# A change to a kernel

A Trainium2 kernel in raw Bass. Each change is traced through the code before it is run; then its result is given, and at the end why.

## The inputs

The reference program's inputs, by name, type and shape:

~~~text
L0_attn_hidden_states: float32 [1, 2048, 128]
L0_attn_Wq: float32 [128, 128]
L0_attn_bq: float32 [128]
L0_attn_Wk: float32 [128, 128]
L0_attn_bk: float32 [128]
L0_attn_Wv: float32 [128, 128]
L0_attn_bv: float32 [128]
L0_attn_Wo: float32 [128, 128]
L0_attn_bo: float32 [128]
L0_attn_rel_W: float32 [3, 256]
L0_attn_rel_b: float32 [3]
L0_attn_logical_bias: float32 [16, 3]
L0_attn_gate_W: float32 [16, 128]
L0_attn_gate_b: float32 [16]
L0_ffn_Wqkv: float32 [6, 128, 3072]
L0_ffn_q_scale: float32 [6, 64]
L0_ffn_k_scale: float32 [6, 64]
L0_ffn_Wo: float32 [6, 1024, 128]
L0_ffn_ln_g: float32 [6, 128]
L0_ffn_ln_b: float32 [6, 128]
L0_ffn_W1: float32 [6, 128, 682]
L0_ffn_b1: float32 [6, 682]
L0_ffn_W2: float32 [6, 341, 128]
L0_ffn_b2: float32 [6, 128]
~~~

## The kernel

This version passes the check below. Parts that the changes do not touch are left out, as marked.

~~~python
from contextlib import ExitStack
import numpy as np
import concourse.bass as bass
from concourse import mybir
ALU = mybir.AluOpType
ACT = mybir.ActivationFunctionType
F32 = mybir.dt.float32
BF16 = mybir.dt.bfloat16
FP16 = mybir.dt.float16
AX = mybir.AxisListType
P = 128
S = 2048
D = 128
NB = S // P
H, HD = 16, 8
HH = H // 2
G = 16
NG = P // G
TERMS = ((0, 0), (0, 1), (0, 2), (1, 0), (1, 1), (2, 0))
GUARD_ROW = len(TERMS) * HD
# ... lines 21 to 23 left out
NT = LAYERS * NB
LH, LD = 16, 64
PAIRS = LH // 2
INNER = LH * LD
WIN = 32
NW = P // WIN
# ... lines 30 to 35 left out
def prepare(nc, io, keep):
    with ExitStack() as ctx:
        sb = lambda n, s, d=F32: ctx.enter_context(nc.sbuf_tensor(n, s, d))
        sem = lambda n: ctx.enter_context(nc.semaphore(n))
        x_in, kst, f, a_col = keep["x_res"], keep["kst"], keep["f"], keep["a_col"]
        ident, tmask, dmask = keep["ident"], keep["tmask"], keep["dmask"]
# ... lines 42 to 66 left out
        kpart = sb("kpart", [P, 3, S], BF16)
        qpart = sb("qpart", [P, 3, S], BF16)
# ... lines 69 to 72 left out
        ones = sb("ones", [3, S], BF16)
# ... lines 74 to 81 left out
        cast = sem("prep_cast")
        gate_x = sem("prep_gate_x")
        rs = sem("prep_rstd")
        picks = sem("prep_picks")
# ... lines 86 to 92 stand in the diff
        W_T, SMALL, XNT, TOK, K_P, F_P, Q_P, V_P, PICK = 0, 1, 2, 6, 7, 11, 19, 23, 27
        GROUPS = 31
# ... lines 95 to 97 left out
        block = ctx.enter_context(nc.Block())
        @block.vector
        def _(dve):
# ... lines 101 to 117 left out
            dve.tensor_copy(smallT[:], bank(SMALL)[:, 0:H + 6]).then_inc(ev_dve, 1)
# ... lines 119 to 164 left out
                dve.tensor_tensor(keep["v9"][:, 4 * c:4 * (c + 1), :, 0:HD],
                                  bank(V_P + c).rearrange("p (b h d) -> p b h d", b=4, h=H),
                                  bv_rows[:].rearrange("p (h d) -> p h d", h=H).unsqueeze(1).broadcast_to([P, 4, H, HD]),
                                  ALU.add).then_inc(ev_dve, 1)
# ... lines 169 to 185 left out
            dve.scalar_tensor_tensor(keep["coef"][:].rearrange("p g h -> p (g h)"), cpart[:, 1, :], tmask[:, 1:2], cfull[:],
                                     ALU.mult, ALU.add)
        @block.scalar
        def _(sc):
# ... lines 190 to 221 left out
        def _(pe):
            def bank(g):
                if g >= 8:
                    sem_, count = evicted[g - 8]
# ... lines 226 to 273 left out
        def _(g):
            g.memset(half[:], -0.5).then_inc(pool, 1)
            g.memset(ones[:], 1.0).then_inc(pool, 1)
            g.wait_ge(v, marks["var"])
            g.tensor_scalar(mv[:, :, 1], mv[:, :, 1], 1e-5, None, ALU.add).then_inc(pool, 1)
            g.wait_ge(pool, 3)
            g.tensor_tensor(rstd[:], mv[:, :, 1], half[:], ALU.pow).then_inc(rs, 1)
            g.wait_ge(row_ld, 16 * ROWS)
            g.wait_ge(v, marks["xn", 3])
            g.tensor_tensor(x_in[:], x_in[:], bo_rows[:].unsqueeze(1).broadcast_to([P, NB, D]), ALU.add).then_inc(bo_done, 1)
        @block.sync
        def _(sp):
# ... lines 286 to 289 left out
            for dst, src in ((ident[:], io["ident"]), (w_nat[:, 1, :], io["Wk"]), (gate_nat[:], io["gate_W"]),
                             (rel_nat[:], io["rel_W"].rearrange("k (a d) -> k a d", a=2))):
                sp.dma_start(dst, src).then_inc(w_ld, 16)
            count = 0
            for dst, src in (
                (rel_b_rows[:], rows(io["rel_b"])), (gate_b_rows[:], rows(io["gate_b"])),
                (lb_rows[:], rows(io["logical_bias"])), (bv_rows[:], rows(io["bv"])), (bo_rows[:], rows(io["bo"])),
                (tmask[:], io["tmask"]), (dmask[:], io["dmask"]),
            ):
# ... lines 299 to 340 stand in the diff
        prob = sb("prob", [P, 2, HH * P])
        colmax = sb("colmax", [P, 2, HH * P])
# ... lines 343 to 352 left out
        guardT = sb("guardT", [2 * 3 * HH // 2, P], BF16)
        outT = sb("outT", [P, 2, P])
# ... lines 355 to 363 stand in the diff
        a_done = sem("a_done")
        a_read = sem("a_read")
# ... lines 366 to 369 left out
        m_done = sem("m_done")
        m_read = sem("m_read")
# ... lines 372 to 380 stand in the diff
        x_first = sem("x_first")
        x_done = sem("x_done")
# ... lines 383 to 399 left out
        p_parts = io["p_parts"]
# ... lines 401 to 407 stand in the diff
            ev = {}
# ... lines 409 to 451 left out
        def _(pe):
# ... lines 453 to 542 left out
            pe.wait_ge(zero_o, 1)
# ... lines 544 to 549 stand in the diff
                relations(psS[:, slot_of("a", a - LEAD)], 0, ul, ja).then_inc(a_done, 1)
# ... lines 551 to 566 left out
        def _(act):
# ... lines 568 to 573 left out
            def clamp(n, q, r, par):
                act.wait_ge(own_done, n // 4 + 1)
                if not (isinstance(n, int) and n < 2):
                    act.wait_ge(x_first, n - 1) if early(n - 2) else act.wait_ge(x_done, n - 1 - FIRST)
                    act.wait_ge(e2_done, n - 1)
                act.activation(top[:, r], f[:, 1, quarter(q)], ACT.Relu, bias=own[:, par, 1:2]).then_inc(u_done, 1)
# ... lines 580 to 584 left out
            def pair_exp(n, r, par):
                act.wait_ge(x_first, n + 1) if early(n) else act.wait_ge(x_done, n + 1 - FIRST)
# ... lines 587 to 593 left out
            def guards(read, ul):
                act.wait_ge(m_read, read)
                par, half = (ul // 2) % 2, ul % 2
                for hp in range(2):
                    r = 64 * hp + GUARD_ROW
                    dst = qst[r:r + 3, par, HH // 2 * half:HH // 2 * (half + 1), :]
                    act.dma_start(dst, guardT[12 * hp:12 * (hp + 1), :]).then_inc(guard_dma, 16)
            def body(it, first=False, last=False):
                for st in range(4 * NB):
# ... lines 603 to 608 left out
                    if opens and o == 0:
                        clamp(n, q, r, par)
                    if closes and o == 2:
                        first_part(n - 1, 1 - r)
                    if opens and o == 2:
# ... lines 614 to 623 stand in the diff
            body(0, first=True)
# ... lines 625 to 628 left out
        def _(pool):
            def copy_own(blk, par):
                src = a_col[:, blk, :] if isinstance(blk, int) else a_col[:, bass.ds(blk, 1), :].rearrange("p a m -> p (a m)")
                if not (isinstance(blk, int) and blk < 2):
                    pool.wait_ge(re_done, (blk - 1) * 4)
                    take_waits(pool, pool_waits)
                pool.tensor_copy(own[:, par, :], src).then_inc(own_done, 1)
# ... lines 636 to 640 left out
            def total(n, r):
                pool.wait_ge(re_done, n + 1)
                pool.wait_ge(rr_done, 4 * n - 4)
                pool.tensor_tensor(tot[:, r], rel[:, r, 0], rel[:, r, 1], ALU.add).then_inc(s1_done, 1)
                pool.wait_ge(s1_done, n + 1 - FIRST)
                pool.wait_ge(e2_done, n + 1)
                pool.tensor_tensor(tot[:, r], tot[:, r], rec[:, r], ALU.add).then_inc(s_done, 1)
            def scaled(n, r):
                pool.wait_ge(rr_done, 4 * n + 4)
                pool.tensor_tensor(rel[:, r], rel[:, r], rec[:, r].unsqueeze(1).broadcast_to([P, 2, QW]), ALU.mult)\
                    .then_inc(pm_done, 1)
            def low_part(n, r):
                pool.wait_ge(hi_done, n + 1)
                pool.tensor_tensor(stage[:, r, :, 1, :], rel[:, r], stage[:, r, :, 0, :], ALU.subtract).then_inc(lo_done, 1)
            def diagonal(block_no, par):
                g0 = block_no * NG
                src = coef[:, g0:g0 + NG, :] if isinstance(g0, int) else coef[:, bass.ds(g0, NG), :]
# ... lines 658 to 668 stand in the diff
                    par = (k + EARLY) // 4 % 2
                    if closes:
                        scaled(n - 1, 1 - r)
                    if opens:
                        pair_args(n, q, r)
                    if closes:
# ... lines 675 to 680 stand in the diff
                        take_waits(pool, pool_waits)
# ... lines 682 to 704 stand in the diff
            body(7, last=True)
        @block.vector
        def _(dve):
            def a_max(a, st, ul, ja):
                dve.wait_ge(a_done, a + 1)
                src, dst = psS[:, slot_of("a", st)].rearrange("p a b -> p (a b)"), colmax[:, ul % 2, :]
                if ja == 0:
                    dve.tensor_copy(dst, src).then_inc(a_read, 1)
                else:
                    dve.wait_ge(a_read, a)
                    dve.tensor_tensor(dst, src, dst, ALU.max).then_inc(a_read, 1)
            def largest(n, q, r, par):
                dve.wait_ge(u_done, n + 1)
                dve.scalar_tensor_tensor(top[:, r], f[:, 0, quarter(q)], own[:, par, 0:1], top[:, r], ALU.add, ALU.max)\
                   .then_inc(top_done, 1)
            def recip(n, r, part):
                if part == 0:
                    dve.wait_ge(s_first, n + 1) if early(n) else dve.wait_ge(s_done, n + 1 - FIRST)
                cols = slice(P * part, P * (part + 1))
                dve.reciprocal(rec[:, r, cols], tot[:, r, cols]).then_inc(rr_done, 1)
            def first_args(n):
                dve.wait_ge(top_done, n + 1)
                if n >= 2:
                    dve.wait_ge(lo_done, n - 1)
                args_of(dve, n, n % 4, n % 2).then_inc(x_first, 1)
            def first_total(n):
                r = n % 2
                dve.wait_ge(re_done, n + 1)
                dve.tensor_tensor(tot[:, r], rel[:, r, 0], rel[:, r, 1], ALU.add).then_inc(s1_first, 1)
# ... lines 734 to 736 left out
            def read_m(kind, n, unit, chain):
# ... lines 738 to 742 left out
                if kind in ("max0", "max1"):
                    u = 1 if kind == "max1" else 0
                    dve.tensor_reduce(rmax[:, 4 * u:4 * u + 4], psM[:].rearrange("p (h j) -> p h j", h=4), AX.X,
                                      ALU.max).then_inc(m_read, 1)
                    if u:
                        dve.wait_ge(m_read, n + 1)
# ... lines 749 to 755 left out
                elif kind == "guard":
                    if not (isinstance(unit, int) and unit < 0):
                        dve.wait_ge(guard_dma, (unit + 1) * 16 * 2)
                    dve.tensor_copy(guardT[:], psM[0:3 * HH, 0:P]).then_inc(m_read, 1)
                elif kind == "out":
                    o = psM[:, 0:2 * P].rearrange("p (h r) -> p h r", r=32)
                    link(dve.reciprocal(rden[:], o[:, :, HD]))
                    half = read_m.half
                    dve.tensor_tensor(heads[:, D // 2 * half:D // 2 * (half + 1)].rearrange("p (h d) -> p h d", d=HD),
                                      o[:, :, 0:HD], rden[:].unsqueeze(2).broadcast_to([P, HH, HD]), ALU.mult)\
                        .then_inc(m_read, 1)
                elif kind == "heads":
# ... lines 768 to 781 stand in the diff
                    for s_, kd in unit_events(w, first, last).items():
# ... lines 783 to 790 left out
            def body(it, first=False, last=False):
                for st in range(4 * NB):
# ... lines 793 to 806 left out
                    if opens and o == 1:
                        largest(n, q, r, (k + EARLY) // 4 % 2)
                    if closes and o == 0:
                        recip(n - 1, 1 - r, 3)
# ... lines 811 to 826 stand in the diff
                        ul, ja = divmod(a, NB)
# ... lines 828 to 846 left out
        def _(sp):
            def queries(block_no, par):
                t0 = block_no * P
                for hp in range(2):
                    src = io["q_stack"].rearrange("r (pair hp) s -> hp r pair s", hp=2)[hp]
                    src = src[:, :, t0:t0 + P] if isinstance(t0, int) else src[:, :, bass.ds(t0, P)]
                    sp.dma_start(qst[64 * hp:64 * hp + GUARD_ROW, par], src).then_inc(q_dma[par], 16)
# ... lines 854 to 878 left out
            def body(it, first=False, last=False):
                for ul in range(4):
                    blk = it * 2 + ul // 2
                    if ul % 2 == 0 and not (first and ul == 0) and not (last and ul == 2):
                        sp.wait_ge(b_done, blk * (2 * NB))
# ... lines 884 to 889 left out
            def local_first():
                hd = LD // 2
                vec = lambda name, lo, n: io[name][0:1, lo:lo + n].rearrange("a f -> (a f)").partition_broadcast(P)
                sp.dma_start(shared["wq0"][:], io["Wqkv"][0, :, 0:INNER]).then_inc(shared["first_dma"], 16)
                sp.dma_start(shared["wk0"][:], io["Wqkv"][0, :, INNER:2 * INNER]).then_inc(shared["first_dma"], 16)
                sp.dma_start(shared["rope01"][:], io["rope"][:, 0:2, :]).then_inc(shared["first_dma"], 16)
                for i, name in enumerate(("q_scale", "k_scale")):
                    for o, lo, w in ((0, 0, LD), (LD, hd, hd), (LD + hd, 0, hd)):
                        sp.dma_start(shared["scale_rows"][:, 0, 2 * LD * i + o:2 * LD * i + o + w], vec(name, lo, w))\
                          .then_inc(shared["first_dma"], 16)
            def store(blk, read):
# ... lines 901 to 907 stand in the diff
                quarter_out(n, n % 4, n % 2, n // 4, n // 4)
# ... lines 909 to 911 left out
                body(it)
# ... lines 913 to 926 stand in the diff
def local_layers(nc, io, shared):
    with ExitStack() as ctx:
        sb = lambda n, s, d=F32: ctx.enter_context(nc.sbuf_tensor(n, s, d))
        sem = lambda n: ctx.enter_context(nc.semaphore(n))
        wqkv = [[shared["wq0"], shared["wk0"], sb("wv0", [P, INNER])], [sb(f"w{i}1", [P, INNER]) for i in "qkv"]]
# ... lines 932 to 935 left out
        b2_rows = sb("b2_rows", [P, 2, D])
# ... lines 937 to 945 stand in the diff
        sq = sb("sq", [P, INNER])
# ... lines 947 to 958 left out
        v2 = sb("v2", [P, 2, NW, 2, PAIRS, LD])
        mx = sb("mx", [P, LH])
        pr = sb("pr", [P, 2, PAIRS, 2, 2 * WIN])
# ... lines 962 to 964 left out
        ot = sb("ot", [P, INNER])
# ... lines 966 to 972 stand in the diff
        half1 = sb("half1", [P, LH])
        xn = sb("xn2", [P, D])
        xnT = sb("xnT2", [P, P])
        gl = sb("gl", [P, 3, P])
# ... lines 977 to 987 stand in the diff
            gelu_done g_done w2_done b2_done xmb_done x3_done v_ready tab_done out_dma""".split()
# ... lines 989 to 994 stand in the diff
        x1b_dma = [sem("x1b_dma0"), sem("x1b_dma1")]
        def load(sp, l, parts=(0, 1, 2)):
            par = l % 2
            vec = lambda name, lo, n: io[name][l:l + 1, lo:lo + n]
            rows = lambda name, lo, n: vec(name, lo, n).rearrange("a f -> (a f)").partition_broadcast(P)
            col = lambda name, lo, n: vec(name, lo, n).rearrange("a f -> f a")
# ... lines 1001 to 1018 left out
            if l == 0:
                sp.dma_start(*wqkv_part(2)).then_inc(v0_dma, 16)
                for dst, src in rest:
                    sp.dma_start(dst, src).then_inc(w0_dma, 16)
# ... lines 1023 to 1046 left out
        LAST = NT - NB
        def has(n):
            return 0 <= n < NT
        with nc.Block() as block:
            @block.tensor
            def _(pe):
# ... lines 1053 to 1067 left out
                for s in STEPS:
# ... lines 1069 to 1150 left out
                    if has(n):
# ... lines 1152 to 1156 left out
                        for i in range(PAIRS):
                            for w in range(NW):
                                last = pe.matmul(o[WIN * w:WIN * (w + 1), P * i:P * (i + 1)], prT[:, i, WIN * w:WIN * (w + 1)],
                                                 v2[:, par, w, :, i, :], start=True, stop=True, skip_group_check=True)
                        last.then_inc(m["pv2_done"], 1)
                    n = s + 1
                    if has(n):
# ... lines 1164 to 1170 stand in the diff
            @block.scalar
            def _(act):
                def copy(dst, src, ready):
                    act.activation(dst, src, ACT.Copy).then_inc(m[ready], 1)
                act.dma_start(mask32[:], io["mask"]).then_inc(m["mask_dma"], 16)
                act.dma_start(rope[:], io["rope"][:, 2:NB, :]).then_inc(rope_dma, 16)
                for s in STEPS:
                    n = s - 1
                    if has(n):
# ... lines 1180 to 1183 left out
                        else:
                            act.wait_ge(m["zero_kT"], 3)
# ... lines 1186 to 1190 left out
                    if has(n):
                        act.wait_ge(m["tq_done"], n + 1)
                        if n > 0:
                            act.wait_ge(m["ssqk_done"], n)
                        act.activation(sq[:], flat[slot["Q", n]], ACT.Square).then_inc(m["sqq_done"], 1)
# ... lines 1196 to 1260 left out
                    if has(n):
                        act.wait_ge(m["xT_done"], n + 1)
                        if n == 0:
                            act.wait_ge(m["zero_kT"], 2)
# ... lines 1265 to 1267 left out
                        carry = zeros[high, :] if n % NB == NB - 1 else psA[high, P - 1:P]
                        act.activation(xsT[high, (n + 1) % 3, 0:1], carry, ACT.Copy).then_inc(m["xT_ready"], 1)
# ... lines 1270 to 1276 stand in the diff
                        pool.wait_ge(m["k_added"], n + 1)
                        pool.wait_ge(m["rn_done"], n + 1)
                        if n > 0:
                            pool.wait_ge(m["kT_done"], n)
                        pool.tensor_tensor(kn[:].rearrange("p (h d) -> p h d", d=LD), k1[:].rearrange("p (h d) -> p h d", d=LD),
                                           rn[:, n % 2, 1, :].unsqueeze(2).broadcast_to([P, LH, LD]), ALU.mult).then_inc(m["kn_done"], 1)
# ... lines 1283 to 1293 left out
                    if has(n):
                        pool.wait_ge(m["tq_done"], n + 1)
                        pool.tensor_tensor(q1[:, n % 2, :], q1[:, n % 2, :], q2[:], ALU.add).then_inc(m["q_added"], 1)
                    n = s + 1
                    if has(n):
# ... lines 1299 to 1301 left out
                        if n > 1:
                            pool.wait_ge(m["tk_done"], n - 1)
                        pool.tensor_tensor(tab[:, n % 2].rearrange("p a b -> p (a b)"),
# ... lines 1305 to 1312 stand in the diff
                        pool.tensor_tensor(k1[:], k1[:], k2[:], ALU.add).then_inc(m["k_added"], 1)
                    if has(n):
                        x = ssq[:].rearrange("p a h -> p (a h)")
                        pool.wait_ge(m["ssqk_done"], n + 1)
# ... lines 1317 to 1329 stand in the diff
                        if n > 0:
                            pool.wait_ge(m["xn_done"], n)
                        pool.tensor_tensor(rstd[:], var[:], half1[:, 0:1], ALU.pow).then_inc(m["rstd_done"], 1)
                    n = s - 6
                    if has(n):
# ... lines 1335 to 1339 left out
                        if n >= LAST:
                            last.then_inc(m["b2_done"], 1)
                            pool.wait_ge(m["b2_done"], n - LAST + 1)
                            pool.wait_ge(x1b_dma[n % 2], ((n - LAST) // 2 + 1) * 16)
# ... lines 1344 to 1346 left out
                    if has(n):
                        x, y, t = ssq[:].rearrange("p a h -> p (a h)"), rn[:, n % 2].rearrange("p a h -> p (a h)"), newton[:]
                        pool.wait_ge(m["root_done"], n + 1)
                        pool.tensor_tensor(t, x, y, ALU.mult).then_inc(m["newton_done"], 1)
                        pool.wait_ge(m["newton_done"], 3 * n + 1)
                        pool.tensor_tensor(t, t, y, ALU.mult).then_inc(m["newton_done"], 1)
                        pool.wait_ge(m["newton_done"], 3 * n + 2)
                        pool.tensor_scalar(t, t, -0.5, 1.5, ALU.mult, ALU.add).then_inc(m["newton_done"], 1)
                        pool.wait_ge(m["newton_done"], 3 * n + 3)
                        pool.tensor_tensor(y, y, t, ALU.mult).then_inc(m["rn_done"], 1)
            @block.vector
            def _(dve):
                def rotate(n, i, q, o1, o2, done):
# ... lines 1360 to 1362 left out
                    tb = lambda row, lo, hi: tab[:, n % 2, row, lo:hi].unsqueeze(1).broadcast_to([P, LH, hi - lo])
                    hd = LD // 2
# ... lines 1365 to 1389 stand in the diff
                        scores = flat[slot["S", n]].rearrange("p (h k) -> p h k", k=2 * WIN)
                        if n > 1:
                            dve.wait_ge(m["pT_done"], n - 1)
                        p = pr[:, n % 2].rearrange("p i a k -> p (i a) k")
                        if n == 0:
                            dve.wait_ge(m["mask_dma"], 16)
                        allowed = mask32[:, 0 if n % NB == 0 else 1, :].unsqueeze(1).broadcast_to([P, LH, 2 * WIN])
                        dve.tensor_tensor(p, scores, allowed, ALU.add).then_inc(m["masked_done"], 1)
# ... lines 1398 to 1402 left out
                    if has(n):
                        dve.wait_ge(m["q_done"], n + 1)
# ... lines 1405 to 1409 left out
                        rotate(n, 0, flat[slot["Q", n]], q1[:, n % 2, :], q2[:], "tq_done")
                    if has(n):
                        dve.wait_ge(m["k_done"], n + 1)
                        if n > 0:
                            dve.wait_ge(m["kn_done"], n)
                        rotate(n, 1, flat[slot["K", n]], k1[:], k2[:], "tk_done")
# ... lines 1416 to 1423 stand in the diff
                        dve.wait_ge(m["sqq_done"], n + 1)
                        if n > 0:
                            dve.wait_ge(m["rn_done"], n)
                        dve.tensor_reduce(ssq[:, 0, :], sq[:].rearrange("p (h d) -> p h d", d=LD), AX.X, ALU.add)\
# ... lines 1428 to 1437 left out
                    if has(n):
                        dve.wait_ge(m["sqk_done"], n + 1)
# ... lines 1440 to 1475 left out
                    if has(n):
# ... lines 1477 to 1480 left out
                        dve.tensor_tensor(ot[:].rearrange("p (h d) -> p h d", d=LD),
                                          flat[slot["O", n]].rearrange("p (h d) -> p h d", d=LD),
                                          rden[:].unsqueeze(2).broadcast_to([P, LH, LD]), ALU.mult).then_inc(m["o_ready"], 1)
                    n = s - 5
                    if has(n):
# ... lines 1486 to 1488 left out
                        for i, (lo, r) in enumerate(FC):
                            last = dve.scalar_tensor_tensor(gT[0:r, i, :], R[slot["h", n]][0:r, 0, P * i:P * (i + 1)],
                                                            b1_cols[0:r, n // NB % 2, i:i + 1], gl[0:r, i, :], ALU.add, ALU.mult)
# ... lines 1492 to 1497 stand in the diff
                for s in range(-1, NT + 7):
                    n = s - 4
                    if has(n):
# ... lines 1501 to 1504 left out
                        done = xs_f_dma[n % 2]
                        sp.dma_start(xs_f[:, n % 2, 0:D // 2], xm[:, b + 1, 0:D // 2]).then_inc(done, 16)
                        sp.dma_start(xs_f[1:P, n % 2, D // 2:D], xm[0:P - 1, b + 1, D // 2:D]).then_inc(done, 16)
                        sp.dma_start(xs_f[0:1, n % 2, D // 2:D], xm[P - 1:P, b, D // 2:D]).then_inc(done, 16)
# ... lines 1509 to 1516 stand in the diff
                        sp.wait_ge(m["x3_done"], n + 1)
                        sp.dma_start(out_rows[:, n % NB, :], xa[:, n % NB, :]).then_inc(m["out_dma"], 16)
                    n = s
                    if has(n):
                        par = n % 2
                        sp.wait_ge(m["v_ready"], n + 1)
                        if n == 0:
                            sp.wait_ge(m["zero_v"], 2)
# ... lines 1525 to 1567 left out
    first = banned | ((np.arange(P) < WIN)[:, None] & (key < 0)[None])
    return {"rope": np.ascontiguousarray(rope),
            "mask": np.stack([np.where(b, f(-1e25), f(0)) for b in (first, banned)], 1).astype(f)}
def program(nc, x, wq, bq, wk, bk, wv, bv, wo, bo, rel_w, rel_b, logical_bias, gate_w, gate_b,
            wqkv, q_scale, k_scale, wo2, ln_g, ln_b, w1, b1, w2, b2, ident, tmask, dmask, rope, mask, out):
    io = {
# ... lines 1574 to 1576 left out
        "W2": w2, "b2": b2, "ident": ident, "tmask": tmask, "dmask": dmask, "rope": rope, "mask": mask, "out": out,
        "q_stack": nc.dram_tensor("q_stack", [GUARD_ROW, H, S], BF16, kind="Internal").ap(),
        "k_parts": nc.dram_tensor("k_parts", [3, HD, H, S], BF16, kind="Internal").ap(),
        "p_parts": nc.dram_tensor("p_parts", [2, 2, 2, P, S], FP16, kind="Internal").ap(),
        "x1": nc.dram_tensor("x1", [S, D], F32, kind="Internal").ap(),
# ... lines 1582 to 1589 stand in the diff
            global_attention(nc, ctx, io, shared)
        local_layers(nc, io, shared)
# ... lines 1592 to 1610 left out
~~~

## The check

Each version is built for the chip and then run in the instruction-level simulator with its race detector on. The run must end, and the outputs must be finite and agree with the reference within bounds. A version can fail by a data race, a semaphore race, a deadlock, NaN or inf, wrong values, a read of memory that it has not written, or a refusal by the build. The simulator fills memory that was never written with NaN and refuses most reads of bytes that still belong to an earlier tile. The race detector takes semaphore waits and drains, with what follows from them, as order. Queue order serves between TensorE's matmuls and transposes, except in the row-tile case below; on another engine it does not order a compute instruction's write after an earlier compute instruction's read, whatever the distance. It also counts as data races, when nothing orders them, two engines on one PSUM bank and 32-partition quadrant, reads included; two matmuls from different row tiles of one tiling mode into one bank and quadrant; and two Pool instructions in which different Q7 cores both read or both write the same 16 partitions, the cores being counted from each operand's start partition. A wait on an engine's compute instruction covers its earlier compute instructions. Most reads of SBUF or PSUM bytes last written under another tensor's name are refused, padding included.

## Change 1, to the kernel above

~~~diff
--- before.py
+++ after.py
@@ -86,7 +86,8 @@
         pool = sem("prep_pool")
         bo_done = sem("prep_bo")
         k_out = sem("prep_k_out")
-        stacks = sem("prep_stacks")
+        q_out = sem("prep_q_out")
+        stacks = keep["stacks"]
         marks = {}
         paired = lambda ap: ap.rearrange("p (half pair hp) -> p half hp pair", half=2, hp=2)
         by_parity = lambda ap: ap.rearrange("p (half hp pair) -> p half hp pair", half=2, hp=2)
@@ -299,42 +300,47 @@
                 sp.dma_start(dst, src).then_inc(row_ld, 16)
                 count += 1
             assert count == ROWS
-            count = 0
             sp.wait_ge(pool, 2)
             for hp in range(2):
                 r = 64 * hp + GUARD_ROW
-                sp.dma_start(kst[r:r + 3], ones[:].unsqueeze(1).broadcast_to([3, H // 2, S])).then_inc(stacks, 16)
-                count += 1
-            sp.wait_ge(cast, 1)
-            sp.dma_start(io["k_parts"][0].rearrange("d h s -> h d s"), kpart[:, 0, :]).then_inc(k_out, 16)
-            sp.wait_ge(cast, 2)
-            sp.dma_start(io["k_parts"][1].rearrange("d h s -> h d s"), kpart[:, 1, :]).then_inc(k_out, 16)
-            sp.wait_ge(v, marks["k_low"])
-            sp.dma_start(io["k_parts"][2].rearrange("d h s -> h d s"), kpart[:, 2, :]).then_inc(k_out, 16)
-            sp.wait_ge(k_out, 16 * 3)
-            for pairs in range(2):
+                sp.dma_start(kst[r:r + 3], ones[:].unsqueeze(1).broadcast_to([3, H // 2, S])).then_inc(stacks[0], 16)
+            def keys_out(part):
+                sp.dma_start(io["k_parts"][part].rearrange("d h s -> h d s"), kpart[:, part, :]).then_inc(k_out, 16)
+            def queries_out(t):
+                dst = io["q_stack"][HD * t:HD * (t + 1)].rearrange("d h s -> h d s")
+                sp.dma_start(dst, qpart[:, TERMS[t][0], :]).then_inc(q_out, 16)
+            def keys_in(pairs):
                 pr = slice(H // 4 * pairs, H // 4 * (pairs + 1))
                 for t, parts in ((0, 3), (3, 2), (5, 1)):
                     for hp in range(2):
                         r = 64 * hp + HD * t
                         src = io["k_parts"][0:parts].rearrange("b d (pair hp) s -> hp (b d) pair s", hp=2)[hp]
-                        sp.dma_start(kst[r:r + HD * parts, pr, :], src[:, pr, :]).then_inc(stacks, 16)
-                        count += 1
-                if pairs == 0:
-                    sp.wait_ge(cast, 4)
-                    sp.wait_ge(v, marks["q_low"])
-                    for t, (qa, _) in enumerate(TERMS):
-                        dst = io["q_stack"][HD * t:HD * (t + 1)].rearrange("d h s -> h d s")
-                        sp.dma_start(dst, qpart[:, qa, :]).then_inc(stacks, 16)
-                        count += 1
-            sp.wait_ge(stacks, 16 * count)
+                        sp.dma_start(kst[r:r + HD * parts, pr, :], src[:, pr, :]).then_inc(stacks[pairs], 16)
+            sp.wait_ge(cast, 1)
+            keys_out(0)
+            sp.wait_ge(cast, 2)
+            keys_out(1)
+            sp.wait_ge(v, marks["k_low"])
+            keys_out(2)
+            sp.wait_ge(cast, 3)
+            for t in range(3):
+                queries_out(t)
+            sp.wait_ge(k_out, 16 * 3)
+            keys_in(0)
+            sp.wait_ge(cast, 4)
+            queries_out(3)
+            queries_out(4)
+            sp.wait_ge(v, marks["q_low"])
+            queries_out(5)
+            keys_in(1)
+            sp.wait_ge(q_out, 16 * len(TERMS))
 ROWS = 7
 WEIGHTS = 9
 def attention(nc, io, keep, shared):
     with ExitStack() as ctx:
         sb = lambda n, s, d=F32: ctx.enter_context(nc.sbuf_tensor(n, s, d))
         sem = lambda n: ctx.enter_context(nc.semaphore(n))
-        kst, qst, v9, coef = keep["kst"], keep["qst"], keep["v9"], keep["coef"]
+        kst, qst, v9, coef, stacks = keep["kst"], keep["qst"], keep["v9"], keep["coef"], keep["stacks"]
         f, a_col, x_res, woT, ident, dmask = keep["f"], keep["a_col"], keep["x_res"], keep["woT"], keep["ident"], keep["dmask"]
         pst = sb("pst", [P, 2, NG, S], FP16)
         diag = sb("diag", [P, 2, NG, H, G], BF16)
@@ -355,9 +361,7 @@
         rden = sb("rden", [P, HH])
         heads = sb("heads", [P, D])
         headsT = sb("headsT", [P, D])
-        mv16, rs16, x1_dma = keep["mv16"], keep["rs16"], keep["x1_dma"]
-        bn1 = sb("bn1", [P, 6])
-        minus_half = sb("minus_half", [P, 1])
+        x1 = sb("x1_sb", [P, D])
         psS = ctx.enter_context(nc.psum_tensor("psS", [P, 3, 2, 512], F32))
         psO = ctx.enter_context(nc.psum_tensor("psO", [P, 512], F32))
         psM = ctx.enter_context(nc.psum_tensor("psM", [P, 512], F32))
@@ -372,9 +376,7 @@
         dch = sem("att_dve_chain")
         guard_in = sem("guard_in")
         guard_dma = sem("guard_dma")
-        ln_st = sem("ln_st")
-        ln_done = sem("ln_done")
-        ln_root = sem("ln_root")
+        x1_dma = sem("x1_dma")
         own_done = sem("own_done")
         u_done = sem("u_done")
         top_done = sem("top_done")
@@ -401,7 +403,7 @@
         QD = 2
         PO = 1
         PI = 8
-        FIRST = 3
+        FIRST = 4
         EARLY = 7
         LAG = 3
         def unit_events(ul, first, last):
@@ -544,6 +546,10 @@
             held = tiles(True, False)
             for a in range(LEAD):
                 ul, ja = divmod(a, NB)
+                if a == 0:
+                    pe.wait_ge(stacks[0], 16 * (2 + 6))
+                if a == NB:
+                    pe.wait_ge(stacks[1], 16 * 6)
                 wait_a(ul, ja, 0)
                 wait_slot(0, held["a", a - LEAD])
                 queries_keys(psS[:, slot_of("a", a - LEAD)], 0, ul, ja, GUARD_ROW)
@@ -614,10 +620,13 @@
                         third(n, r)
                     if opens and o == 3:
                         pair_exp(n, r, par)
+            clamp(0, 0, 0, 0)
+            clamp(1, 1, 1, 0)
             for n in range(EARLY):
-                clamp(n, n % 4, n % 2, n // 4)
                 third(n, n % 2)
                 pair_exp(n, n % 2, n // 4)
+                if n + 2 < EARLY:
+                    clamp(n + 2, (n + 2) % 4, n % 2, (n + 2) // 4)
                 if n >= 1:
                     first_part(n - 1, (n - 1) % 2)
             guards(3, 0)
@@ -658,11 +667,6 @@
                 pool.tensor_tensor(diag[:, par].rearrange("p g h i -> p (g h) i"),
                                    src.rearrange("p g h -> p (g h)").unsqueeze(2).broadcast_to([P, NG * H, G]),
                                    dmask[:].unsqueeze(1).broadcast_to([P, NG * H, G]), ALU.mult).then_inc(diag_done, 1)
-            def root(blk):
-                pool.wait_ge(ln_done, blk + 1)
-                pool.tensor_scalar(mv16[:, blk, 1:2], mv16[:, blk, 1:2], 1e-5, None, ALU.add).then_inc(ln_root, 1)
-                pool.wait_ge(ln_root, 2 * blk + 2)
-                pool.tensor_tensor(rs16[:, blk:blk + 1], mv16[:, blk, 1:2], minus_half[:], ALU.pow).then_inc(ln_root, 1)
             def body(it, first=False, last=False):
                 for k in range(8):
                     _, _, n, q, r, opens, closes = windows(it, 8 * k, last)
@@ -675,6 +679,8 @@
                         low_part(n - 1, 1 - r)
                     if opens:
                         total(n, r)
+                    if first and k == 0:
+                        diagonal(1, 1)
                     if k % 4 == 0 and not (first and k == 0) and not (last and k == 4):
                         blk = it * 2 + k // 4
                         pool.wait_ge(b_done, blk * (2 * NB))
@@ -682,23 +688,18 @@
                         diagonal(blk + 1, (k // 4 + 1) % 2)
                     if k % 4 == 0 and not last:
                         copy_own(it * 2 + 2 + k // 4, k // 4 % 2)
-                    if k % 4 == 1 and not (first and k == 1):
-                        root(it * 2 + k // 4 - 1)
-            pool.memset(minus_half[:], -0.5).then_inc(ln_root, 1)
             copy_own(0, 0)
             copy_own(1, 1)
             diagonal(0, 0)
             for n in range(EARLY):
+                if n >= 1:
+                    scaled(n - 1, (n - 1) % 2)
                 if n >= FIRST:
                     pair_args(n, n % 4, n % 2)
                 if n >= 1:
-                    scaled(n - 1, (n - 1) % 2)
+                    low_part(n - 1, (n - 1) % 2)
                 if n >= FIRST:
                     total(n, n % 2)
-                if n >= 1:
-                    low_part(n - 1, (n - 1) % 2)
-                if n == 2:
-                    diagonal(1, 1)
             body(0, first=True)
             for it in range(1, 7):
                 body(it)
@@ -768,14 +769,10 @@
                     dve.tensor_copy(headsT[:], psM[:, 0:P]).then_inc(m_read, 1)
                 else:
                     blk = (unit - 1) // 2
-                    dve.tensor_tensor(x_res[:, blk, :], psM[:, 0:D], x_res[:, blk, :], ALU.add).then_inc(m_read, 1)
-                    if blk < NB - 1:
-                        dve.wait_ge(m_read, n + 1)
-                        if blk > 0:
-                            dve.wait_ge(ln_done, blk)
-                        dve.bn_stats(bn1[:], x_res[:, blk, :]).then_inc(ln_st, 1)
-                        dve.wait_ge(ln_st, blk + 1)
-                        dve.bn_aggr(mv16[:, blk, :], bn1[:]).then_inc(ln_done, 1)
+                    xr = x_res[:, blk, :] if isinstance(blk, int) else x_res[:, bass.ds(blk, 1), :].rearrange("p a d -> p (a d)")
+                    if not (isinstance(blk, int) and blk == 0):
+                        dve.wait_ge(x1_dma, blk * 16)
+                    dve.tensor_tensor(x1[:], psM[:, 0:D], xr, ALU.add).then_inc(m_read, 1)
             def chain_before(it, ul, step, first, last):
                 n = 5 if first else it * 24 + 4
                 for w in range(ul + 1):
@@ -811,16 +808,21 @@
                     if opens and o >= 5:
                         recip(n, r, o - 5)
             dve.memset(psO[:], 0.0).then_inc(zero_o, 1)
+            largest(0, 0, 0, 0)
+            first_args(0)
+            largest(1, 1, 1, 0)
             for n in range(LEAD // 4 + LAG):
-                if n < EARLY:
-                    largest(n, n % 4, n % 2, n // 4)
-                if n < FIRST:
+                if 1 <= n < FIRST:
                     first_args(n)
-                for part in range(4):
-                    if 1 <= n and (n < EARLY or n == EARLY and part < 3):
-                        recip(n - 1, (n - 1) % 2, part)
                 if n < FIRST:
                     first_total(n)
+                for part in range(4):
+                    if n < FIRST:
+                        recip(n, n % 2, part)
+                    elif FIRST < n and (n < EARLY or n == EARLY and part < 3):
+                        recip(n - 1, (n - 1) % 2, part)
+                if n + 2 < EARLY:
+                    largest(n + 2, (n + 2) % 4, n % 2, (n + 2) // 4)
                 for part in range(4):
                     a = 4 * (n - LAG) + part
                     if 0 <= a < LEAD:
@@ -901,7 +903,8 @@
                 sp.wait_ge(m_read, read)
                 take_waits(sp, sp_waits)
                 dst = io["x1"].rearrange("(b p) d -> p b d", p=P)
-                sp.dma_start(dst[:, blk, :], x_res[:, blk, :]).then_inc(x1_dma, 16)
+                dst = dst[:, blk, :] if isinstance(blk, int) else dst[:, bass.ds(blk, 1), :].rearrange("p a d -> p (a d)")
+                sp.dma_start(dst, x1[:]).then_inc(x1_dma, 16)
             queries(0, 0)
             queries(1, 1)
             for n in range(EARLY - 1):
@@ -913,14 +916,15 @@
             local_first()
             body(7, last=True)
             store(NB - 1, 20 * 7 + 20 - 3 + 3)
+            sp.wait_ge(x1_dma, 16 * NB)
 def global_attention(nc, ctx, io, shared):
     sb = lambda n, s, d=F32: ctx.enter_context(nc.sbuf_tensor(n, s, d))
     keep = {
-        "x_res": shared["xm"][:, 1:NB + 1, :], "ident": shared["ident"], "mv16": shared["mv16"], "rs16": shared["rs16"],
-        "x1_dma": shared["x1_dma"], "tmask": sb("tmask", [P, 2]),
+        "x_res": sb("x_res", [P, NB, D]), "ident": shared["ident"], "tmask": sb("tmask", [P, 2]),
         "dmask": sb("dmask", [P, G]), "kst": sb("kst", [P, H // 2, S], BF16), "qst": sb("qst", [P, 2, H // 2, P], BF16),
         "v9": sb("v9", [P, NB, H, HD + 1]), "coef": sb("coef", [P, P, H], BF16), "f": sb("f", [P, 2, S]),
         "a_col": sb("a_col", [P, NB, 2]), "woT": sb("woT", [P, D]),
+        "stacks": [ctx.enter_context(nc.semaphore(f"stacks{i}")) for i in range(2)],
     }
     prepare(nc, io, keep)
     attention(nc, io, keep, shared)
@@ -937,9 +941,10 @@
         ln_cols = sb("ln_cols", [P, 2, 2])
         scale_rows, rope01, first_dma = shared["scale_rows"], shared["rope01"], shared["first_dma"]
         xa = sb("xa", [P, NB, D])
-        xm, ident, mv16, rs16, x1_dma = (shared[n] for n in ("xm", "ident", "mv16", "rs16", "x1_dma"))
+        xm = sb("xm", [P, NB + 1, D])
         rope = sb("rope", [P, NB - 2, 4 * LD])
         mask32 = sb("mask32", [P, 2, 2 * WIN])
+        ident = shared["ident"]
         xsT = sb("xsT", [P, 3, P])
         zeros = sb("zeros", [P, 1])
         tab = sb("tab", [P, 2, 4, LD])
@@ -966,7 +971,6 @@
         otT = sb("otT", [P, PAIRS, P])
         xs_f = sb("xs_f", [P, 2, D])
         bn = sb("bn2", [P, 6])
-        bn15 = sb("bn15", [P, 6])
         mv = sb("mv2", [P, 2])
         var = sb("var", [P, 1])
         rstd = sb("rstd2", [P, 1])
@@ -977,11 +981,14 @@
         gT = sb("gT", [P, 3, P])
         xmb = sb("xmb", [P, D])
         x1b = sb("x1b", [P, 2, D])
+        bn16 = sb("bn16", [P, NB, 6])
+        mv16 = sb("mv16", [P, NB, 2])
+        rs16 = sb("rs16", [P, NB])
         R = [ctx.enter_context(nc.psum_tensor(f"R{i}", [P, 2, 512], F32)) for i in range(3)]
         flat = [r[:].rearrange("p a b -> p (a b)") for r in R]
         psA = ctx.enter_context(nc.psum_tensor("psA", [P, 512], F32))
         psB = ctx.enter_context(nc.psum_tensor("psB", [P, 512], F32))
-        names = """mask_dma masks_ready xa_ready zero_kT zero_v ln15 w_dma xT_done xT_ready q_done k_done v_done sqq_done sqk_done tq_done tk_done
+        names = """mask_dma xa_ready zero_kT zero_v moments roots w_dma xT_done xT_ready q_done k_done v_done sqq_done sqk_done tq_done tk_done
             ssqq_done ssqk_done clamp_done log_done root_done newton_done rn_done q_added k_added kn_done qT_done kT_done qT_ready
             kT_ready s_done masked_done mx_done sub_done scaled_done exp_done sum_done rden_done pT_done pT_ready pv2_done o_ready
             oT_done oT_ready wo_done x2_done st_done lnv_done eps_done rstd_done xn_done xnT_done xnT_ready h_done
@@ -989,6 +996,7 @@
         m = {n: sem(n) for n in names}
         v0_dma = sem("v0_dma")
         w0_dma = sem("w0_dma")
+        xm_dma = [sem(f"xm_dma{i}") for i in range(2)]
         rope_dma = sem("rope_dma")
         v2_dma = [sem("v2_dma0"), sem("v2_dma1")]
         xs_f_dma = [sem("xs_f_dma0"), sem("xs_f_dma1")]
@@ -1164,7 +1172,7 @@
                         if n >= NB:
                             pe.wait_ge(m["x3_done"], n - NB + 1)
                         else:
-                            pe.wait_ge(m["xa_ready"], n + 1)
+                            pe.wait_ge(m["xa_ready"], min(n, 2) + 1)
                         if n > 4:
                             pe.wait_ge(m["x2_done"], n - 4)
                         pe.transpose(psA[:, 0:P], xa[:, n % NB, :], ident[:]).then_inc(m["xT_done"], 1)
@@ -1270,7 +1278,14 @@
                     act.preload_act_table_set("natural_log_exp_and_others")
             @block.gpsimd
             def _(pool):
-                pool.memset(half1[:], -0.5).then_inc(m["ln15"], 1)
+                def roots(lo, hi, done):
+                    pool.wait_ge(m["moments"], done + 1)
+                    pool.tensor_scalar(mv16[:, lo:hi, 1], mv16[:, lo:hi, 1], 1e-5, None, ALU.add).then_inc(m["roots"], 1)
+                    pool.wait_ge(m["roots"], done + 1)
+                    pool.tensor_tensor(rs16[:, lo:hi], mv16[:, lo:hi, 1], half1[:, 0:hi - lo], ALU.pow).then_inc(m["roots"], 1)
+                pool.memset(half1[:], -0.5).then_inc(m["roots"], 1)
+                pool.memset(v2[:, 0], 0.0).then_inc(m["zero_v"], 1)
+                roots(0, 2, 1)
                 for s in STEPS:
                     n = s - 1
                     if has(n):
@@ -1305,8 +1320,9 @@
                                            rope01[:, n % NB, :] if n % NB < 2 else rope[:, n % NB - 2, :],
                                            scale_rows[:, n // NB % 2, :], ALU.mult).then_inc(m["tab_done"], 1)
                         if n == 0:
+                            roots(2, NB, 3)
                             pool.memset(vs[:, 1, :], 0.0).then_inc(m["zero_v"], 1)
-                            pool.memset(v2[:], 0.0).then_inc(m["zero_v"], 1)
+                            pool.memset(v2[:, 1], 0.0).then_inc(m["zero_v"], 1)
                     n = s
                     if has(n):
                         pool.wait_ge(m["tk_done"], n + 1)
@@ -1317,13 +1333,6 @@
                         pool.tensor_scalar(x, x, 1e-24, None, ALU.max).then_inc(m["clamp_done"], 1)
                     n = s - 4
                     if has(n):
-                        if n == 0:
-                            pool.wait_ge(m["ln15"], 3)
-                            pool.tensor_scalar(mv16[:, NB - 1, 1:2], mv16[:, NB - 1, 1:2], 1e-5, None, ALU.add)\
-                                .then_inc(m["ln15"], 1)
-                            pool.wait_ge(m["ln15"], 4)
-                            pool.tensor_tensor(rs16[:, NB - 1:NB], mv16[:, NB - 1, 1:2], half1[:, 0:1], ALU.pow)\
-                                .then_inc(m["ln15"], 1)
                         pool.wait_ge(m["lnv_done"], n + 1)
                         pool.tensor_scalar(var[:], mv[:, 1:2], 1e-5, None, ALU.add).then_inc(m["eps_done"], 1)
                         pool.wait_ge(m["eps_done"], n + 1)
@@ -1365,25 +1374,29 @@
                     dve.tensor_tensor(o1, q, tb(2 * i, 0, LD), ALU.mult)
                     dve.tensor_tensor(o2[:, :, 0:hd], q[:, :, hd:LD], tb(2 * i + 1, 0, hd), ALU.mult)
                     dve.tensor_tensor(o2[:, :, hd:LD], q[:, :, 0:hd], tb(2 * i + 1, hd, LD), ALU.mult).then_inc(m[done], 1)
-                def normed(b):
-                    dve.tensor_scalar(xa[:, b, :], xm[:, b + 1, :], mv16[:, b, 0:1], rs16[:, b:b + 1], ALU.subtract, ALU.mult)\
-                       .then_inc(m["xa_ready"], 1)
+                def moments(lo, hi, done):
+                    dve.wait_ge(xm_dma[0 if lo == 0 else 1], 16)
+                    for b in range(lo, hi):
+                        last = dve.bn_stats(bn16[:, b, :], xm[:, b + 1, :])
+                    last.then_inc(m["moments"], 1)
+                    dve.wait_ge(m["moments"], done + 1)
+                    for b in range(lo, hi):
+                        last = dve.bn_aggr(mv16[:, b, :], bn16[:, b, :])
+                    last.then_inc(m["moments"], 1)
                 dve.memset(xsT[:], 0.0).then_inc(m["zero_kT"], 1)
                 dve.memset(zeros[:], 0.0).then_inc(m["zero_kT"], 1)
-                normed(0)
-                normed(1)
                 dve.memset(xm[:, 0, :], 0.0)
                 dve.memset(kT[:], 0.0).then_inc(m["zero_kT"], 1)
+                moments(0, 2, 0)
+                dve.wait_ge(m["roots"], 3)
+                for b in range(2):
+                    dve.tensor_scalar(xa[:, b, :], xm[:, b + 1, :], mv16[:, b, 0:1], rs16[:, b:b + 1], ALU.subtract, ALU.mult)                       .then_inc(m["xa_ready"], 1)
+                moments(2, NB, 2)
+                dve.wait_ge(m["roots"], 5)
+                for b in range(2, NB):
+                    last = dve.tensor_scalar(xa[:, b, :], xm[:, b + 1, :], mv16[:, b, 0:1], rs16[:, b:b + 1], ALU.subtract, ALU.mult)
+                last.then_inc(m["xa_ready"], 1)
                 for s in STEPS:
-                    n = s + 2
-                    if s >= 0 and n < NB:
-                        if n == NB - 1:
-                            dve.wait_ge(m["ln15"], 5)
-                        normed(n)
-                    if s == 0:
-                        dve.bn_stats(bn15[:], xm[:, NB, :]).then_inc(m["ln15"], 1)
-                        dve.wait_ge(m["ln15"], 2)
-                        dve.bn_aggr(mv16[:, NB - 1, :], bn15[:]).then_inc(m["ln15"], 1)
                     n = s - 2
                     if has(n):
                         dve.wait_ge(m["s_done"], n + 1)
@@ -1416,8 +1429,6 @@
                     n = s - 4
                     if has(n):
                         dve.wait_ge(m["wo_done"], n + 1)
-                        if n == 0:
-                            dve.wait_ge(x1_dma, 16 * NB)
                         dve.tensor_tensor(xm[:, n % NB + 1, :], psA[:, 0:D], xa[:, n % NB, :], ALU.add).then_inc(m["x2_done"], 1)
                     n = s
                     if has(n):
@@ -1492,6 +1503,9 @@
                         last.then_inc(m["g_done"], 1)
             @block.sync
             def _(sp):
+                xm_rows = io["x1"].rearrange("(b p) d -> p b d", p=P)
+                sp.dma_start(xm[:, 1:3, :], xm_rows[:, 0:2, :]).then_inc(xm_dma[0], 16)
+                sp.dma_start(xm[:, 3:NB + 1, :], xm_rows[:, 2:NB, :]).then_inc(xm_dma[1], 16)
                 load(sp, 0)
                 x_rows = io["x1"].rearrange("(b p) d -> p b d", p=P)
                 out_rows = io["out"].rearrange("a (b p) d -> p (a b) d", p=P)
@@ -1509,8 +1523,6 @@
                     if has(n) and n >= LAST:
                         if n >= LAST + 2:
                             sp.wait_ge(m["xmb_done"], n - 1)
-                        if n == LAST:
-                            sp.wait_ge(x1_dma, 16 * NB)
                         sp.dma_start(x1b[:, n % 2, :], x_rows[:, n % NB, :]).then_inc(x1b_dma[n % 2], 16)
                     n = s - 7
                     if has(n) and n >= LAST:
@@ -1582,8 +1594,7 @@
     }
     with ExitStack() as outer:
         sb = lambda n, s, d=F32: outer.enter_context(nc.sbuf_tensor(n, s, d))
-        shared = {"xm": sb("xm", [P, NB + 1, D]), "ident": sb("ident", [P, P]), "mv16": sb("mv16", [P, NB, 2]),
-                  "rs16": sb("rs16", [P, NB]), "x1_dma": outer.enter_context(nc.semaphore("x1_dma")),
+        shared = {"ident": sb("ident", [P, P]),
                   "wq0": sb("wq0", [P, INNER]), "wk0": sb("wk0", [P, INNER]), "scale_rows": sb("scale_rows", [P, 2, 4 * LD]),
                   "rope01": sb("rope01", [P, 2, 4 * LD]), "first_dma": outer.enter_context(nc.semaphore("first_dma"))}
         with ExitStack() as ctx:
~~~

### Trace

1. The diff, in order.
 - Prepare semaphores: `prep_stacks` goes, `q_out` comes, and `stacks` becomes a kept pair.
 - Prepare's SP stream: the `ones`, `k_parts`, `q_stack` and `kst` DMAs are reordered, and the final `stacks` wait is replaced by one on `q_out`.
 - Attention: `x1` staging replaces the in-place `x_res` add, `ln_*` goes, and `FIRST` is 4.
 - PE gains waits on `stacks`.
 - ACT, Pool and DVE warm-up loops are reordered, `root` goes, and `diagonal(1, 1)` moves.
 - `store` sends `x1`, and SP waits for `x1_dma` at the end.
 - Local: `xm`, `mv16` and `rs16` are allocated there. `xm` is loaded by two DMAs, with `moments`/`roots` counters, three `xa_ready` increments and a split `v2` memset.

2. Key stacks. `stacks[0]` receives two `ones` DMAs and the six of `keys_in(0)`, 8·16 = 128; PE waits `16 * (2 + 6)`. `stacks[1]` receives six, 96, and PE waits 96 at a = 16. Does unit 0 touch pairs of the second half? `keys_in(0)` fills pairs 0..3, and `guards` maps `ul % 2` to pairs `HH // 2 * half`, 4 per unit, so unit 0 needs only pairs 0..3. Is a = 16 inside the loop? DVE must reach n = 7 for `n == EARLY and part < 3`, so `LEAD // 4 + 3` is at least 8 and LEAD at least 20. Both waits are reached.

3. DRAM reads. `keys_in` follows `sp.wait_ge(k_out, 16 * 3)`. `queries_out(0..2)` use part 0 after `cast` 3, 3 and 4 use part 1 after `cast` 4, and 5 uses part 2 after `q_low`, matching `TERMS`. Six increments make 96, and `sp.wait_ge(q_out, 16 * len(TERMS))` covers both the freeing of `qpart` and the later reads of `q_stack`. `kpart` is covered by `k_out`.

4. What of `ones`, the SBUF source of the first two DMAs? It belongs to prepare's stack, and no printed line in prepare waits for `stacks[0]` any more. The Trainium skill's DMA page says completion is not FIFO per issuing engine. The first wait on their own semaphore is PE's at a = 0. Whether an attention tensor is laid over `ones` and written before that depends on allocations in left-out lines (42 to 66, 69 to 72, 343 to 352) and on what leaving a `Block` drains. A writer such as `colmax` comes after `a_done`, hence after the PE wait; `diag` or `pst` would not. This stays open as a possible race.

5. Warm-up with FIRST = 4, first trips. DVE runs `largest(0)`, `first_args(0)`, `largest(1)`. ACT runs `clamp(0)`, `clamp(1)`, `third(0)`, `pair_exp(0)` (`x_first` 1), then `clamp(2)` (`x_first` 1, `e2_done` 1). DVE n = 0 runs `first_total(0)`, four `recip(0)` and `largest(2)` (`u_done` 3, from `clamp(2)`). Pool n = 1 runs `scaled(0)` at `rr_done` 4, which is met. DVE n = 1 gives `x_first` 2, which frees `pair_exp(1)`, `clamp(3)` and `first_part(0)`; then Pool's `low_part(0)` gives `lo_done` 1. DVE n = 2 `first_args(2)` needs `lo_done` 1. No cycle.

6. Is `tot[:, 0]` overwritten by `first_total(2)` while `recip(0)` reads it? DVE order alone is not enough. `re_done` 3 follows ACT's wait on `x_first` 3, whose instruction comes after `recip(0)` on DVE, so that wait covers the read. `largest(2)` against the read in `first_args(0)`: `clamp(2)` waited for `x_first` 1 and `largest(2)` waits for `clamp(2)`. Closed.

7. Handover, n = 4. Pool's `scaled(3)` waits `rr_done` 16, which DVE reaches at n = 3. `pair_args(4)` gives `x_done` 1; `pair_exp(4)` waits 4+1-4 = 1, and `clamp(6)` waits 6-1-4 = 1. `low_part(3)` needs `hi_done` 4, issued by ACT after `clamp(6)`, which waits only on `x_done` 1 and `e2_done` 5. `total(4)` waits `rr_done` 12 and `s1_done` 1, then gives `s_done` 1. DVE skips `recip` at n = 4, does `recip(4)` at 5, `recip(5)` at 6 and three parts of `recip(6)` at 7. Pool n = 5 waits `rr_done` 20, met by `recip(4)`. Each number is served once. `clamp(4)` uses par 1 with `own_done` 2, supplied by `copy_own(1, 1)`.

8. `diagonal(1, 1)` now follows `total(7)` in the body. Block 1 begins at a = 32, beyond the first units, and the increment order of `diag_done` stays block 0, 1, 2. No earlier consumer of block 1 is printed.

9. `x1`. For block b > 0 DVE waits `x1_dma` at 16·b before overwriting; `store` waits `m_read` first. SP's last wait, `16 * NB`, orders both the freeing of `x1` and the local DRAM loads. One transfer at a time is in flight on that counter, since store b+1 follows the DVE write that waited for store b. The add has one PSUM input and one SBUF input, legal on VectorE.

10. Local moments. `moments` goes 1, waits 1, 2; then 3, waits 3, 4. `roots` goes 1 by memset; Pool waits moments 2, adds (2), waits 2, pow (3); DVE waits 3. The second round gives 4 and 5, and DVE waits 5. `half1` has 16 columns against 14 used. `xm[:, 1:3]` and `xm[:, 3:17]` each have their own DMA semaphore. Pool's second roots call sits at s = -1, while DVE's `moments(2, NB, 2)` precedes its STEPS loop and depends only on `roots` 3. No cycle. `xa_ready` counts 1, 2, 3 against `min(n, 2) + 1`.

11. Split `v2` memset. `zero_v` is now 1 for `v2[:, 0]`, 2 for `vs`, 3 for `v2[:, 1]`. SP's n = 0 wait of 2 covers `v2[:, 0]` and `vs`. What orders the n = 1 DMA into `v2[:, 1]`? SP waits `v_ready` 2. Pool's `v2[:, 1]` memset is at s = -1, before its `rn_done` and `kn_done` for n = 0. ACT at s = 1 opens with tile 0's transposed operands, which come from `kn_done` 1, so a `v_ready` 2 issued later in that step is ordered behind the memset. The exact place of ACT's V copy is left out.

12. `x2_done` writes to `xm` no longer need `x1_dma`, since SBUF `xm` is no longer a store source; its DVE moment reads lie far behind the `wo_done` chain. `x_rows` is read only after attention has waited for all stores. Removed `ln15` waits leave no printed waiter.

13. Weighing. Counters, the handover to Pool at n = 4 and the local normalisation all close. The riskiest access is the read of `ones` at the end of prepare; the first printed line that waits on its own semaphore is `pe.wait_ge(stacks[0], 16 * (2 + 6))`, and an overlap before that line cannot be formed from the printed allocations. The second is `v2[:, 1]`, closed by `v_ready` behind Pool's later work. The forecast is a pass, with a data race as the main alternative.

Verdict before the run: it passes the check (chance of passing: 57 in 100).

### Result

The version passed the check. It also gave the right result on a Trainium2 chip.

## Why change 1 passed

A near version deadlocked:

~~~text
DeadlockException: Deadlock detected!
simulate(): machine quiescent with 31 timeline(s) still parked — deadlock:
  core 0 I-38939: parked on SemWait { wait: SyncWait { sync_type: semaphore, id: 165, ant_name: Some("xa_ready"), wait_mode: sem_ge_imm, wait_value: Some(1), wait_reg: None }, receive_overhead_ns: 29 }
  core 0 I-53261: parked on SemWait { wait: SyncWait { sync_type: semaphore, id: 171, ant_name: Some("xT_done"), wait_mode: sem_ge_imm, wait_value: Some(1), wait_reg: None }, receive_overhead_ns: 4 }
[cut]
~~~

From that version to this one:

~~~diff
--- before.py
+++ after.py
@@ -1282,5 +1282,5 @@
                     pool.wait_ge(m["moments"], done + 1)
                     pool.tensor_scalar(mv16[:, lo:hi, 1], mv16[:, lo:hi, 1], 1e-5, None, ALU.add).then_inc(m["roots"], 1)
-                    pool.wait_ge(m["roots"], done + 2)
+                    pool.wait_ge(m["roots"], done + 1)
                     pool.tensor_tensor(rs16[:, lo:hi], mv16[:, lo:hi, 1], half1[:, 0:hi - lo], ALU.pow).then_inc(m["roots"], 1)
                 pool.memset(half1[:], -0.5).then_inc(m["roots"], 1)
~~~

The easiest place to break is the new counter pair in the local layers, where one semaphore `roots` carries both the add and the pow. The memset of `half1` makes it 1. In `roots(0, 2, 1)` the `tensor_scalar` makes it 2, `pool.wait_ge(m["roots"], done + 1)` waits for 2, and the pow makes it 3, the value DVE waits for. In `roots(2, NB, 3)` the numbers are 4, a wait for 4, then 5, which DVE's second wait takes.

The near version waited for `done + 2`, which is 3 in the first call. The only increment to 3 is the pow behind that wait on the same Pool queue, so Pool parks for ever. DVE then stays at `dve.wait_ge(m["roots"], 3)` and never increments `xa_ready`. The message shows waits for `xa_ready` 1 and `xT_done` 1. These fit PE before its first transpose and a consumer of that transpose. The Pool and DVE waits are not in the printed part, so their being parked is likely, by count. The deciding rule comes from the code: a wait may ask only for increments that do not stand behind it.

The trace in hindsight. The forecast was right. Step 10 decided it: its counts of `roots` (1, 2, wait 2, 3; then 4 and 5) and `moments` recount correctly, and the inner wait of `roots` is what the near version broke; its `moments` counts are the same. Two small falsehoods. Step 10: "depends only on `roots` 3"; `moments(2, NB, 2)` also waits for `xm_dma[1]` at 16 and for `moments` 3. Step 7: `clamp(6)` "waits only on `x_done` 1 and `e2_done` 5"; it also waits for `own_done` 2. Neither makes a cycle. Step 4 (`ones` left without a wait on its own semaphore in prepare) and step 11 (the place of ACT's V copy) rested on left-out lines. The pass settles both for the checker's race detector. The right chip result shows no harm there but does not prove an order.

To carry over. When one semaphore counts both steps of a two-step helper called with a base value, write out its value after each increment for every call, and check that the inner wait asks for the first step's increment and not for the one it guards.
